# A change to a kernel

A Trainium2 kernel in Tile. Each change is traced through the code before it is run; then its result is given, and at the end why.

## The reference

~~~python
import numpy as np
import jax
import jax.numpy as jnp
def _softmax(x, axis=-1):
    return jax.nn.softmax(x, axis=axis)
def _gelu(x):
    return jax.nn.gelu(x, approximate=True)
def _silu(x):
    return jax.nn.silu(x)
def _sigmoid(x):
    return jax.nn.sigmoid(x)
def _layernorm(x, axis=-1, eps=1e-5):
    m = jnp.mean(x, axis=axis, keepdims=True)
    v = jnp.var(x, axis=axis, keepdims=True)
    return (x - m) / jnp.sqrt(v + eps)
def _scatter_add(tgt, idx, src, axis=0):
    return tgt.at[idx].add(src)
def _segment_sum(src, seg, n):
    return jax.ops.segment_sum(src, seg, n)
kernel_name = 'mk_conv_seq_d1_conv_nchw512_10f044'
def setup_inputs(seed: int = 0):
    np.random.seed(seed)
    _w = jnp.asarray
    def _rec_inputs():
        import jax
        import jax.numpy as jnp
        _gk = jax.random.key(seed)
        x = 7.22e-05 + 1 * jax.random.normal(jax.random.fold_in(_gk, 1), (16, 512, 32, 32), jnp.float32)
        return x
    x = _rec_inputs()
    def _L0_conv_setup():
        import jax, jax.numpy as jnp
        import numpy as np
        NUM_HEADS = 4
        NUM_GROUPS = 8
        EPS = 1e-05
        key = jax.random.key(seed)
        ks = jax.random.split(key, 4)
        b, c, h, w = (16, 512, 32, 32)
        x = jax.random.normal(ks[0], (b, c, h, w), dtype=jnp.float32)
        norm_gamma = jnp.ones((c,), dtype=jnp.float32)
        norm_beta = jnp.zeros((c,), dtype=jnp.float32)
        qkv_w = jax.random.normal(ks[1], (3 * c, c), dtype=jnp.float32) * c ** (-0.5)
        qkv_b = jnp.zeros((3 * c,), dtype=jnp.float32)
        proj_w = jax.random.normal(ks[2], (c, c), dtype=jnp.float32) * c ** (-0.5)
        proj_b = jnp.zeros((c,), dtype=jnp.float32)
        return {'x': x, 'norm_gamma': norm_gamma, 'norm_beta': norm_beta, 'qkv_w': qkv_w, 'qkv_b': qkv_b, 'proj_w': proj_w, 'proj_b': proj_b}
    _L0_conv_all = _L0_conv_setup()
    _L0_conv_in = {k: v for k, v in _L0_conv_all.items() if k in ('norm_gamma', 'norm_beta', 'qkv_w', 'qkv_b', 'proj_w', 'proj_b', )}
    del _L0_conv_all
    return {
        "x": x,
        "L0_conv_norm_gamma": _L0_conv_in["norm_gamma"],
        "L0_conv_norm_beta": _L0_conv_in["norm_beta"],
        "L0_conv_qkv_w": _L0_conv_in["qkv_w"],
        "L0_conv_qkv_b": _L0_conv_in["qkv_b"],
        "L0_conv_proj_w": _L0_conv_in["proj_w"],
        "L0_conv_proj_b": _L0_conv_in["proj_b"],
    }
def reference(x, L0_conv_norm_gamma, L0_conv_norm_beta, L0_conv_qkv_w, L0_conv_qkv_b, L0_conv_proj_w, L0_conv_proj_b):
    import jax
    import jax.numpy as jnp
    def _L0_conv_ref(x, norm_gamma, norm_beta, qkv_w, qkv_b, proj_w, proj_b):
        import jax, jax.numpy as jnp
        import numpy as np
        NUM_HEADS = 4
        NUM_GROUPS = 8
        EPS = 1e-05
        b, c, h, w = x.shape
        nh = NUM_HEADS
        dh = c // nh
        n = h * w
        xg = x.reshape(b, NUM_GROUPS, -1)
        mu = jnp.mean(xg, axis=-1, keepdims=True)
        var = jnp.var(xg, axis=-1, keepdims=True)
        xn = ((xg - mu) * jax.lax.rsqrt(var + EPS)).reshape(b, c, h, w)
        xn = xn * norm_gamma[:, None, None] + norm_beta[:, None, None]
        qkv = jnp.einsum('oc,bchw->bohw', qkv_w, xn) + qkv_b[:, None, None]
        q, k, v = jnp.split(qkv, 3, axis=1)
        def to_heads(t):
            return t.reshape(b, nh, dh, n).transpose(0, 1, 3, 2)
        q, k, v = (to_heads(q), to_heads(k), to_heads(v))
        scale = dh ** (-0.5)
        attn = jax.nn.softmax(jnp.einsum('bhnd,bhmd->bhnm', q, k) * scale, axis=-1)
        out = jnp.einsum('bhnm,bhmd->bhnd', attn, v)
        out = out.transpose(0, 1, 3, 2).reshape(b, c, h, w)
        out = jnp.einsum('oc,bchw->bohw', proj_w, out) + proj_b[:, None, None]
        return x + out
    def _gn(v, G=32, eps=1e-5):
        B_, C_, H_, W_ = v.shape
        g = v.reshape(B_, G, C_ // G, H_, W_)
        m = jnp.mean(g, axis=(2, 3, 4), keepdims=True)
        s = jnp.var(g, axis=(2, 3, 4), keepdims=True)
        return ((g - m) / jnp.sqrt(s + eps)).reshape(v.shape)
    def _ln_c(v, eps=1e-6):
        m = jnp.mean(v, axis=1, keepdims=True)
        s = jnp.var(v, axis=1, keepdims=True)
        return (v - m) / jnp.sqrt(s + eps)
    def _ln_t(v, eps=1e-5):
        m = jnp.mean(v, axis=-1, keepdims=True)
        s = jnp.var(v, axis=-1, keepdims=True)
        return (v - m) / jnp.sqrt(s + eps)
    def _to_tokens(v):
        B_, C_, H_, W_ = v.shape
        return v.reshape(B_, C_, H_ * W_).transpose(0, 2, 1)
    def _from_tokens(t, like):
        B_, C_, H_, W_ = like.shape
        return t.transpose(0, 2, 1).reshape(B_, C_, H_, W_)
    x = _L0_conv_ref(x, L0_conv_norm_gamma, L0_conv_norm_beta, L0_conv_qkv_w, L0_conv_qkv_b, L0_conv_proj_w, L0_conv_proj_b)
    return x
~~~

## The kernel

This version passes the check below. Parts that the changes do not touch are left out, as marked.

~~~python
import math
from contextlib import ExitStack, nullcontext
import concourse.bass as bass
import concourse.tile as tile
from concourse import mybir
from concourse.bass import ds, ts
from concourse.masks import make_identity
from concourse._compat import with_exitstack
F32 = mybir.dt.float32
I32 = mybir.dt.int32
AF = mybir.ActivationFunctionType
ALU = mybir.AluOpType
AX = mybir.AxisListType
P = 128
HEADS = 4
# ... lines 16 to 21 left out
class Norm:
# ... lines 23 to 27 left out
    def chunk(self, mv, x, c):
        for step in self.chunk_steps(mv, x, c):
            step()
# ... lines 31 to 38 left out
    def group(self, mv, first=0):
        for step in self.group_steps(mv, first):
            step()
        return self.result
    def group_steps(self, mv, first=0, sign=1.0):
# ... lines 44 to 69 left out
    def shift(self, mu, sc, first=0):
# ... lines 71 to 84 left out
def attention_block(
    ctx: ExitStack,
    tc: tile.TileContext,
    x: bass.AP,
    gamma: bass.AP,
    beta: bass.AP,
    qkv_wT: bass.AP,
    qk_b: bass.AP,
    v_b: bass.AP,
    proj_wT: bass.AP,
    proj_b: bass.AP,
    out: bass.AP,
):
    nc = tc.nc
    B, C, N = x.shape
    NCC = C // P
    NH2 = N // HALF
    NB = N // P
    GC = C // GROUPS
    SCALE = 1.0 / math.sqrt(C // HEADS)
    assert C // HEADS == P and P % GC == 0 and GC % 32 == 0 and NCC == 4 and NH2 == 2
    dims = (B, C, N, NCC, NH2, NB, GC, SCALE)
    const = ctx.enter_context(tc.tile_pool(name="const", bufs=1))
    avg = const.tile([P, P], F32, name="avg")
    neghalf = const.tile([P, NCC], F32, name="neghalf")
    gamma_sb = const.tile([P, NCC], F32, name="gamma_sb")
    beta_sb = const.tile([P, NCC], F32, name="beta_sb")
    qkb_sb = const.tile([P, 2 * NCC], F32, name="qkb_sb")
    vb_sb = const.tile([P, NCC], F32, name="vb_sb")
    projb_sb = const.tile([P, NCC], F32, name="projb_sb")
    flag = const.tile([1, 1], I32, name="flag")
    consts = (avg, neghalf, gamma_sb, beta_sb, qkb_sb, vb_sb, projb_sb)
    sources = (gamma, beta, qkv_wT, qk_b, v_b, proj_wT, proj_b)
    with ExitStack() as fast:
        fast_path(fast, tc, x, sources, out, consts, flag, dims)
    redo = nc.values_load(flag[0:1, 0:1], min_val=0, max_val=1,
                          skip_runtime_bounds_check_because="a comparison's result: 0 or 1")
    with tc.If(redo > 0, label="redo"):
        with ExitStack() as general:
            general_path(general, tc, x, sources, out, consts, dims)
FACTORS = {
    1: ("a11", "b11"), 2: ("a12", "b21"), 3: ("s4", "b22"), 4: ("a22", "t4"),
    5: ("s1", "t1"), 6: ("s2", "t2"), 7: ("s3", "t3"),
}
SLOTS = {
    "a11": (0, 0), "a12": (0, 1), "s1": (0, 2), "s2": (0, 3),
    "a21": (1, 0), "s3": (1, 0), "a22": (1, 1), "s4": (1, 2),
}
PARTS = (4, 3)
KC = 2
Q = 256
OUTER = ((1, 5), (2, 6), (7, 4), (3,))
ORDER = (1, 2, 6, 5, 7, 4, 3)
THIRDS = ((7, 8), (5, 2), (3, 4), (0, 1), (11, 6), (13, 10), (9,), (14, 12))
W3 = 342
S3 = (0, 341, 682)
H3 = W3 // 2
RAW_B = {7: (0, 2), 8: (1, 0), 10: (1, 1), 13: (0, 1)}
RAW_A = {3: (1, 0), 4: (2, 1), 5: (2, 0), 9: (0, 1)}
FORMS_B = {
    1: ((5, "+", (0, 0), (0, 2)), (2, "+", (0, 2), (1, 0))),
    2: ((3, "-", (0, 0), (1, 0)), (4, "+", (1, 0), (1, 2))),
    3: ((0, "-", (1, 1), (1, 2)), (1, "-", 3, (0, 1))),
    4: ((11, "+", (0, 2), 0), (6, "-", (0, 2), (1, 2))),
    6: ((9, "+", 1, (1, 1)),),
    7: ((14, "-", (0, 0), (0, 1)), (12, "-", (0, 1), 11)),
}
FORMS_A = (
    (8, "+", (1, 0), (1, 1)), (2, "-", 8, (2, 1)), (7, "-", 2, (2, 0)),
    (13, "+", (0, 0), (1, 0)), (11, "-", 13, 7), (10, "+", (0, 1), (1, 1)),
    (0, "+", 10, 11), (6, "-", (2, 1), (1, 1)), (12, "+", (0, 0), (2, 0)),
    (14, "+", (0, 0), (0, 1)), (1, "-", (1, 0), (0, 1)),
)
PLACES = (
    (0, (0, 2)), (1, (0, 1)), (2, (0, 1)), (1, (0, 2)), (0, (1, 2)), (2, (0, 2)),
    (1, (1,)), (1, (0, 2)),
)
BIASED = {0: "-q-v", 2: "v", 3: "v", 5: "k+v", 12: "k-v", 14: "q+v"}
# ... lines 163 to 170 stand in the diff
FIRST_UNITS = (
    1, 0, 1, 1, 1, 2, 1, 2, 2, 1, 1, 2, 3, 2, 3, 3, 2, 2, 3, 4, 3, 4, 4, 3, 3, 4, 4, 4, 4,
)
def fast_path(ctx, tc, x, sources, out, consts, flag, dims):
    nc = tc.nc
    B, C, N, NCC, NH2, NB, GC, SCALE = dims
    gamma, beta, qkv_wT, qk_b, v_b, proj_wT, proj_b = sources
    avg, neghalf, gamma_sb, beta_sb, qkb_sb, vb_sb, projb_sb = consts
    HC = C // 2
    PAIRS = HEADS // 2
    DRAM, PSUM = bass.MemoryType.DRAM, bass.MemoryType.PSUM
    one = ctx.enter_context(tc.tile_pool(name="one", bufs=1))
    wpool = ctx.enter_context(tc.tile_pool(name="w", bufs=2))
    xpool = ctx.enter_context(tc.tile_pool(name="x", bufs=1))
    tpool = ctx.enter_context(tc.tile_pool(name="t", bufs=1))
    rpool = ctx.enter_context(tc.tile_pool(name="r", bufs=1))
    qkpool = ctx.enter_context(tc.tile_pool(name="qk", bufs=PAIRS))
    vpool = ctx.enter_context(tc.tile_pool(name="v", bufs=3))
    opool = ctx.enter_context(tc.tile_pool(name="o", bufs=HEADS + 2))
    ppool = ctx.enter_context(tc.tile_pool(name="p", bufs=3))
    lpool = ctx.enter_context(tc.tile_pool(name="l", bufs=1))
    upool = ctx.enter_context(tc.tile_pool(name="u", bufs=2))
    ypool = ctx.enter_context(tc.tile_pool(name="y", bufs=2))
    gn = ctx.enter_context(tc.tile_pool(name="gn", bufs=2))
    dpool = ctx.enter_context(tc.tile_pool(name="rows", bufs=4, space=DRAM))
    kept = ctx.enter_context(tc.tile_pool(name="kept", bufs=1, space=DRAM))
    ps_s = ctx.enter_context(tc.tile_pool(name="ps_s", bufs=2, space=PSUM))
    ps_o = ctx.enter_context(tc.tile_pool(name="ps_o", bufs=1, space=PSUM))
    ps_a = ctx.enter_context(tc.tile_pool(name="ps_a", bufs=2, space=PSUM))
    opening_banks = ExitStack()
    banks = {"first": opening_banks.enter_context(
        tc.tile_pool(name="ps_y", bufs=2, space=PSUM)
    )}
    def other_banks():
        opening_banks.close()
        banks["own"] = ctx.enter_context(tc.tile_pool(name="ps_z", bufs=1, space=PSUM))
    spans = one.tile([BLK, B * HEADS], F32, name="spans")
    ones = one.tile([BLK, 1], F32, name="ones")
    table = one.tile([P, 2, BLK], F32, name="table")
    xs, xb, vs, qs, ks, os_, ob = {}, {}, {}, {}, {}, {}, {}
    mvs, scaled, xw, qw = {}, {}, {}, {}
    old = min(OLD, B)
    every_x = xpool.tile([P, NCC * N], F32, tag="x", name="x")
    def load_x(b, chunks=range(NCC)):
        for c in chunks:
            if b not in xw:
                xw[b] = every_x
            xs[b, c] = xw[b][:, ts(c, N)]
            for half in range(NH2 if b == 0 else 1):
                i = ts(half, HALF) if b == 0 else ds(0, N)
                eng = nc.gpsimd if b > 0 else nc.scalar if half == 1 else nc.sync
                dma = eng.dma_start(xs[b, c][:, i], x[b, ts(c, P), i])
                if b > 0:
                    tc.keep_in_program_order(dma)
    home = {
        h: tpool.tile([P, 4, HALF], F32, tag=f"home{h}", name=f"home_{h}") for h in "AB"
    }
    load_x(0)
    primer = one.tile([BLK, 1], F32, name="primer")
    nc.gpsimd.memset(ones, 1.0)
    nc.scalar.activation(primer, ones, AF.Exp)
    nc.vector.memset(avg, 0.0)
    for g in range(P // GC):
        nc.vector.memset(avg[ts(g, GC), ts(g, GC)], 1.0 / GC)
    nc.vector.memset(neghalf, -0.5)
    nc.gpsimd.memset(table, 0.0)
    for t, src in ((gamma_sb, gamma), (beta_sb, beta)):
        nc.gpsimd.dma_start(t, src)
    norm = Norm(nc, gn, ps_o, avg, neghalf, gamma_sb, beta_sb, NCC, N, ("o0", "o1"))
    def stats_steps(b, c):
        mean, spread_ = table[:, 0, c : c + 1], table[:, 1, c : c + 1]
        t = {}
        def first():
            if b == 1 and c < KC:
                if c == 0:
                    beside["junk"] = opool.tile([P, N], F32, tag="o", name="junk_1")
                t["junk"] = beside["junk"]
            else:
                t["junk"] = lpool.tile(
                    [P, N], F32, tag="rinv" if b > old and c < NCC - 1 else "tt",
# ... lines 251 to 264 left out
    def stats_group(b):
# ... lines 266 to 289 left out
        def part(n, step):
            with tc.issue_after(added[b - 1, 1, n].ins), tc.high_priority(2 * URGENT):
                step()
        first, second = (2, 3) if b == 1 else (3, 4) if b <= old else (2, 2)
# ... lines 294 to 352 left out
    for site in (*range(PAIRS), "proj", "v"):
        for g, group in enumerate(OUTER):
            for t, m in enumerate(PARTS):
                store[site, g, t] = kept.tile(
                    [P, len(group), m, P], F32, name=f"kept_{site}_{g}_{t}"
                )
    def stage_blocks(site):
        raw = raw_blocks(site)
# ... lines 361 to 366 left out
        for n in names[:4]:
            load_block(st[n].rearrange("p (s d) -> p s d", d=P), raw[n])
# ... lines 369 to 372 left out
    def group_weights(site, g, first):
        group = OUTER[g]
        n = len(group)
# ... lines 376 to 387 left out
        st, raw = stage[site], raw_blocks(site)
        for i, p in enumerate(group):
            name = FACTORS[p][0]
            for t in range(2):
                rows = w[t][:, i, 0:2, :]
                flat = rows.rearrange("p s d -> p (s d)")
                if name in raw:
                    nc.sync.dma_start(
                        rows, raw[name][:, ts(t, P)].rearrange("(k p) d -> p k d", p=P)
# ... lines 397 to 429 left out
        first = 0
# ... lines 431 to 551 left out
    def two_levels(name, site, b, blocks, finish, sums="make", homes="BBBB", prepare=None):
# ... lines 553 to 604 left out
        def group_units(g):
            group = OUTER[g]
            n = len(group)
# ... lines 608 to 630 left out
            def out_(which, a, c=None):
# ... lines 632 to 639 left out
                else:
                    if g == 0:
                        turns = b < old and (b > 0 or site not in range(PAIRS))
                        turns = turns and (site != "proj" or b + 1 < old)
# ... lines 644 to 662 left out
            def empty(dst, src, row):
# ... lines 664 to 667 left out
                if not prepare or not any(f in BIASED_PROJ for f in group):
                    nc.scalar.copy(dst, src)
                    return
                for i, f in enumerate(group):
# ... lines 672 to 683 left out
            def unit(*steps):
                def one():
                    for f in steps:
# ... lines 687 to 692 left out
            def end():
                combine(g)
                if g == len(OUTER) - 1:
                    with placed():
                        run(pending)
                    pending.clear()
# ... lines 699 to 737 left out
        def combine(g):
# ... lines 739 to 762 left out
            elif g == 3 and opening:
# ... lines 764 to 776 left out
                beside["second head"] = second_head
# ... lines 778 to 807 left out
            head_tiles(b, pair)
            i = of * HEADS + h
            return nc.vector.scalar_tensor_tensor(
                st[b, h][:, ts(half, HALF)], a, qkb_sb[:, i : i + 1], c, ALU.add, ALU.add
            )
        return two_levels(
            f"qk_{b}_{pair}", pair, b, lambda: xb[b], finish,
            "make" if pair or b == 0 else "keep",
            "ABBB" if pair else "ABAB" if b > 0 else "BCBC",
        )
    def v_units(b, jj):
        def mm(acc, i, first):
            wi, bn = wv[FACTORS[i][0]], FACTORS[i][1]
            for k in range(KC):
                for g in range(2):
                    ins = nc.tensor.matmul(
                        acc[:, ts(g, HC)], xb[b][bn][k][:, ts(2 * jj + g, P)], wi[:, k, :],
                        start=(first and g == 0 and k == 0), stop=(k == KC - 1),
                        skip_group_check=True,
                    )
                    if first and i != 2:
                        tc.keep_in_program_order(ins)
                    run(between.pop((jj, i, 2 * k + g), ()))
        def out_(which, a, c=None):
            pair, half = int(which[1]) - 1, int(which[2]) - 1
            if (b, pair) not in vs:
                vs[b, pair] = vpool.tile([P, 2, NB, P], F32, tag="v", name=f"v_{b}_{pair}")
            j = half * (NB // 2) + 2 * jj
            dst = vs[b, pair][:, :, j : j + 2, :].rearrange("p h j d -> p j h d")
            def view(t):
                return t.rearrange("p (j h d) -> p j h d", j=2, h=2)
            if c is None:
                nc.scalar.copy(dst, view(a))
            else:
                nc.vector.tensor_add(dst, view(a), view(c))
        return strassen(f"v_{b}_{jj}", mm, out_, upper_first=True)
    def v_groups(b):
        rows = {}
        def finish(which, h, a, c):
            pair, half = int(which[1]) - 1, int(which[2]) - 1
            if h == 0:
                rows["to"] = ypool.tile(
                    [P, KC, HALF], F32, tag="y", name=f"vt_{b}_{pair}_{half}"
                )
            t = c if which == "c22" else a
            i = 2 * pair + h
            nc.vector.scalar_tensor_tensor(t, a, vb_sb[:, i : i + 1], c, ALU.add, ALU.add)
            turn_v(b, pair, half, h, t, rows["to"][:, h], rows)
        return two_levels(f"v_{b}", "v", b, lambda: xb[b], finish, "load", "ABAB")
    def turn_v(b, pair, half, h, t, u, rows):
        n = P // BLK
        to = u.rearrange("p (q i j) -> p j q i", q=n, i=BLK)
        of = t.rearrange("p (j q i) -> p j q i", q=n, i=BLK)
        for k in range(HALF // P):
            nc.vector.transpose(to[:, k], of[:, k])
        if h == 0:
            rows[half] = dpool.tile(
                [2 * P, HALF], F32, tag="v", name=f"vd_{b}_{pair}_{half}"
            )
        nc.gpsimd.dma_start(rows[half][ts(h, P), :], u)
        if h == 1:
            read_v(b, pair, half, rows[half])
    def read_v(b, pair, half, rows):
        n = P // BLK
        if (b, pair) not in vs:
            vs[b, pair] = vpool.tile(
                [P, NH2, 2, P, NB // NH2], F32, tag="v", name=f"v_{b}_{pair}"
            )
        for q in range(n):
            nc.gpsimd.dma_start(
                vs[b, pair][ts(q, BLK), half].rearrange(
                    "m h (k i) j -> m (h k) (i j)", k=n
                ),
                rows.rearrange("(k m) (q e) -> q m k e", m=BLK, q=n)[q],
            )
    def wide_x(b, r, n):
        return xw[b][:, ts(r, KC * N)].rearrange("p (k n) -> p k n", k=KC)[
            :, :, ds(S3[n], W3)
        ]
    def thirds(b):
        first = b == old
        R, forms, made, sums, wts = {}, {}, {}, {}, {}
        pending, waiting = [], []
        late["heads"] = False
        late["reads"] = []
        count = len(THIRDS)
        def parts(G):
            return divmod(G, count)
        def size(G):
            return len(THIRDS[G % count])
        def block(G, i, r, ch):
            f = THIRDS[G % count][i]
            if f in RAW_B:
                return xw[b][:, ds(raw_at(f, r, ch), H3)]
            return forms[G][:, r, i, ts(ch, H3)]
        def raw_at(f, r, ch):
            row, n = RAW_B[f]
            return (KC * row + r) * N + S3[n] + ch * H3
        def all_blocks(G, r, ch):
            group = THIRDS[G % count]
            if group[0] in RAW_B:
                first_, last_ = (raw_at(f, r, ch) for f in group)
                d = last_ - first_
                begin = min(first_, NCC * N - 2 * d)
                assert begin >= 0 and first_ - begin + H3 <= d
                return xw[b][:, ds(begin, 2 * d)].rearrange(
                    "p (i q) -> p i q", q=d
                )[:, :, ds(first_ - begin, H3)]
            return forms[G][:, r, : size(G), ts(ch, H3)]
        def make_forms(G):
            p, g = parts(G)
            if g not in FORMS_B:
                return
            n = size(G)
            forms[G] = tpool.tile([P, KC, 2, W3], F32, tag="f", bufs=3, name=f"f_{b}_{G}")
            def of(what):
                return wide_x(b, *what) if isinstance(what, tuple) else made[what]
            for i, (f, op, a, c) in enumerate(FORMS_B[g]):
                made[f] = forms[G][:, :, i, :]
                eng = nc.vector
                (eng.tensor_add if op == "+" else eng.tensor_sub)(made[f], of(a), of(c))
        def sum_tile(G, m):
            k = int(m[1]) - 1
            n = size(G)
            if (G, "all") not in sums:
                t = home_c if HOMES[G] == "C" else home[HOMES[G]].rearrange("p m q -> p (m q)")
                sums[G, "all"] = t[:, : 4 * n * H3].rearrange("p (m i q) -> p m i q", m=4, q=H3)
            sums[G, m] = sums[G, "all"][:, k]
            return sums[G, m]
        def make_sum(G, m):
            p, g = parts(G)
            if p:
                return
            n = size(G)
            to = sum_tile(G, m)
            a, c = {
                "t1": ("b12", "b11"), "t2": ("b22", "t1"), "t3": ("t2", "b11"),
                "t4": ("b21", "t2"),
            }[m]
            def of(what):
                if what[0] == "t":
                    return sums[G, what]
                return all_blocks(G, int(what[1]) - 1, int(what[2]) - 1)
            with ExitStack() as order:
                if G == 0 and m in ("t1", "t2"):
                    order.enter_context(tc.issue_after(added[b - 1, 1, NB - 1].ins))
                    order.enter_context(tc.high_priority(URGENT))
                nc.vector.tensor_sub(to, of(a), of(c))
            if m in ("t2", "t4"):
                i = 2 * (m == "t4")
                t = dpool.tile(
                    [P, 2, n, H3], F32, tag=f"{m}_{g}_", bufs=1, name=f"kept3_{m}_{g}"
                )
                inner_kept[b, g, m] = t
                nc.gpsimd.dma_start(t, sums[G, "all"][:, i : i + 2])
        def load_sum(G, m):
            g = G % count
            for k in range(4):
                sum_tile(G, f"t{k + 1}")
            i = 2 * (m == "t4")
            nc.sync.dma_start(sums[G, "all"][:, i : i + 2], inner_kept[b, g, m])
        def load_weights(G, t):
            p, g = parts(G)
            m, n = PARTS[t], size(G)
            wts[G, t] = wpool.tile([P, 2, m, P], F32, tag=f"w{t}", name=f"w{t}_{b}_{G}")
            if first and G not in EARLY:
                load_quads(p, g, t, wts[G, t], nc.sync)
            else:
                nc.sync.dma_start(wts[G, t][:, :n], store3[p, g, t])
        def sum_weights(G):
            p, g = parts(G)
            if first and G not in EARLY:
                w = [wts[G, t] for t in range(2)]
                with tc.issue_after(late["third"].ins), tc.high_priority(URGENT):
                    inner_weights(w, size(G), ("s1",))
        def more_weights(G):
            if first and G not in EARLY:
                w = [wts[G, t] for t in range(2)]
                with tc.high_priority(URGENT):
                    behind(added[max(added)], lambda: inner_weights(w, size(G), ("s3",)))
        def keep_weights(G, t):
            p, g = parts(G)
            if first and G not in EARLY:
                nc.sync.dma_start(store3[p, g, t], wts[G, t][:, : size(G)])
        def evict(dst, src, row, G):
            p, g = parts(G)
            n = size(G)
            group = THIRDS[g]
            dst, src = (
                t if t.ndim == 3 else t.rearrange("p (i q) -> p i q", q=H3) for t in (dst, src)
            )
            if not any(f in BIASED for f in group):
                nc.scalar.copy(dst, src)
                return
            for i, f in enumerate(group):
                if f not in BIASED:
                    nc.scalar.copy(dst[:, i, :], src[:, i, :])
                    continue
                nc.scalar.activation(
                    dst[:, i, :], src[:, i, :], AF.Identity, bias=column(BIASED[f], p, row)
                )
        def column(what, p, row):
            k = KC * p + row
            return biases[what][:, k : k + 1]
        where_is = {}
        def reserve(G):
            g = G % count
            i, slots = PLACES[g]
            for f, s in zip(THIRDS[g], slots):
                assert (i, s) not in where_is.values(), (G, f, where_is)
                where_is[f] = i, s
        def at(f, row=None):
            i, s = where_is[f]
            return R[i][:, s] if row is None else R[i][:, s, row, :]
        def group_units(G):
            p, g = parts(G)
            n = size(G)
            group = THIRDS[g]
            def mm(acc, j, start):
                an, bn = FACTORS[j]
                t, slot = SLOTS[an]
                for i in range(n):
                    moving = sums[G, bn][:, i, :] if bn[0] == "t" else block(
                        G, i, int(bn[1]) - 1, int(bn[2]) - 1
                    )
                    latest["product"] = nc.tensor.matmul(
                        acc[:, ts(i, H3)], wts[G, t][:, i, slot, :], moving,
                        start=(start and i == 0), stop=True, skip_group_check=True,
                    )
            def out_(which, a, c=None):
                row, half = int(which[1]) - 1, int(which[2]) - 1
                i, slots = PLACES[g]
                if which == "c11":
                    while pending and pending[0][0] <= G - 2:
                        pending.pop(0)[1]()
                    reserve(G)
                if i not in R:
                    R[i] = rpool.tile([P, 3, 2, W3], F32, tag=f"r{i}", name=f"r3_{b}_{i}")
                step = slots[-1] - slots[0] if n > 1 else 1
                dst = R[i][:, slots[0] : slots[-1] + 1 : step, row, ts(half, H3)]
                def view(t):
                    return t[:, : n * H3].rearrange("p (i q) -> p i q", q=H3)
                with tc.high_priority(URGENT):
                    if c is None:
                        evict(dst, view(a), row, G)
                    else:
                        out = nc.vector.tensor_add(dst, view(a), view(c))
                        if which == "c22":
                            late["third"] = out
            us = strassen(
                f"t_{b}_{G}", mm, out_, n * H3,
                copy=lambda dst, src, row: evict(dst, src, row, G), seeded=True,
            )
            def before(k):
                def after_(H, kk, f, *args):
                    if H < 2 * count and k == kk:
                        f(H, *args)
                if G == 0 and k == 0:
                    load_weights(0, 0)
                    load_weights(0, 1)
                    make_sum(0, "t1")
                    make_sum(0, "t2")
                if G == 0 and k == 1:
                    make_sum(0, "t3")
                    make_sum(0, "t4")
                after_(G + 1, 0, load_weights, 0)
                after_(G + 1, 1 if first and G + 1 not in EARLY else 3, load_weights, 1)
                after_(G, 1, sum_weights)
                after_(G, 2, more_weights)
                after_(G, 3, keep_weights, 0)
                after_(G, 5, keep_weights, 1)
                after_(G + 1, 1, make_forms)
                after_(G + 1, 2, make_sum, "t1")
                after_(G + 1, 3, make_sum, "t2")
                after_(G + 1, 4, make_sum, "t3")
                after_(G + 1, 5, make_sum, "t4")
                H = FOLLOWS.get(G)
                if H is not None:
                    for hh in H:
                        for kk, m in ((4, "t2"), (6, "t4")):
                            after_(hh, kk, load_sum, m)
            def unit(k):
                def one():
                    before(k)
                    us[k]()
                    if k == len(us) - 1:
                        combine(G)
                    if pending:
                        pending.pop(0)[1]()
                    if waiting and late["heads"]:
                        run(waiting)
                        waiting.clear()
                    if G == 2 * count - 1 and k == len(us) - 1:
                        late["tail"] = [f for _, f in pending]
                        pending.clear()
                return one
            return [unit(k) for k in range(len(us))]
        def turn_part(p, h, part):
            half, q = divmod(part, 2)
            if (p, half) not in turned:
                turned[p, half] = [
                    ypool.tile([P, KC, HALF], F32, tag="y", name=f"vu_{b}_{p}_{half}"), 0
                ]
            u = turned[p, half][0]
            n = P // BLK
            to = u[:, h].rearrange("p (q i j) -> p j q i", q=n, i=BLK)[:, ds(2 * q, 2)]
            of = made["vt"][:, h, ts(part, Q)].rearrange("p (j q i) -> p j q i", q=n, i=BLK)
            for k in range(2):
                nc.vector.transpose(to[:, k], of[:, k])
            turned[p, half][1] += 1
            if turned[p, half][1] < 2 * KC:
                return
            rows = dpool.tile([2 * P, HALF], F32, tag="v", name=f"vd_{b}_{p}_{half}")
            nc.gpsimd.dma_start(rows.rearrange("(h p) e -> p h e", h=KC), u)
            def back():
                read_v(b, p, half, rows)
            if p == 0:
                back()
            else:
                late["reads"].append(back)
        turned = {}
        def combine(G):
            p, g = parts(G)
            def free(*fs):
                for f in fs:
                    del where_is[f]
            def op(add, o, i, j, frees=()):
                def one():
                    a, c = at(i), at(j)
                    (nc.vector.tensor_add if add else nc.vector.tensor_sub)(at(o), a, c)
                    free(*frees)
                pending.append((G, one))
            def final(m, n, add, i, j, frees=()):
                def qk():
                    head_tiles(b, p)
                    dst = qw[b, p][m // 2][:, :, ds(S3[n], W3)]
                    (nc.vector.tensor_add if add else nc.vector.tensor_sub)(dst, at(i), at(j))
                    free(*frees)
                def q_or_k():
                    if p == 0 or late["heads"]:
                        qk()
                    else:
                        waiting.append(qk)
                def v():
                    if "vt" not in made:
                        made["vt"] = vpool.tile([P, KC, N], F32, tag="v", name=f"vt_{b}")
                    (nc.vector.tensor_add if add else nc.vector.tensor_sub)(
                        made["vt"][:, :, ds(S3[n], W3)], at(i), at(j)
# ... lines 1156 to 1235 left out
    def take(where):
# ... lines 1237 to 1244 left out
        builder.clear()
# ... lines 1246 to 1260 left out
            def of(what):
                return quads(2 * what[0] + what[1]) if isinstance(what, tuple) else made[what]
            for f, op, a, e in FORMS_A[first:last]:
                eng = nc.vector
                made[f] = slot(f)
                (eng.tensor_add if op == "+" else eng.tensor_sub)(made[f], of(a), of(e))
        def send(first, last):
            for i in (first, first + 4):
                e = min(last, i + 4 if i == first else last)
                t = builder["tiles"][2 if i % 6 == 0 else 1]
                t = t[:, : e - i] if i % 6 == 0 else t[:, ds(2, e - i)]
                nc.sync.dma_start(forms_kept[p, c][:, i:e], t)
        def send_raw():
            for f, n in ((9, 2), (4, 1), (5, 1)):
                m, k = RAW_A[f]
                t = builder["tiles"][(2 * m + k) // 4]
                nc.sync.dma_start(
                    forms_kept[p, c][:, ds(kept_a.index(f), n)],
                    t[:, ds((2 * m + k) % 4, n)],
                )
        def first_sends():
            send(0, 6)
            send_raw()
        return (
            load, lambda: behind(added[max(added)], lambda: add(0, 3)),
            lambda: behind(added[max(added)], lambda: add(3, 6)),
            first_sends,
            lambda: behind(added[max(added)], lambda: add(6, 9)),
            lambda: behind(added[max(added)], lambda: add(9, 11)), lambda: send(6, 11),
        )
    def load_quads(p, g, c, w, eng):
        at = [kept_a.index(f) for f in THIRDS[g]]
        if len(at) == 2 and at[1] == at[0] + 1:
            eng.dma_start(w[:, :, 0:2, :], forms_kept[p, c][:, ds(at[0], 2)])
            return
        for i, k in enumerate(at):
            eng.dma_start(w[:, i, 0:2, :], forms_kept[p, c][:, k])
    def inner_weights(w, n, which=("s1", "s3")):
        def of(m):
            t, s = SLOTS[m]
            return w[t][:, :n, s, :]
        if "s1" in which:
            nc.vector.tensor_add(of("s1"), of("a21"), of("a22"))
        if "s3" in which:
            nc.vector.tensor_sub(of("s3"), of("a11"), of("a21"))
        if "s1" in which:
            nc.vector.tensor_sub(of("s2"), of("s1"), of("a11"))
        if "s3" in which:
            nc.vector.tensor_sub(of("s4"), of("a12"), of("s2"))
    def inner_steps(p, g, turn):
        n = len(THIRDS[g])
        w = {}
        def load():
            for t, m in enumerate(PARTS):
                flat = builder["tiles"][2 if t else turn].rearrange("p s k d -> p (s k d)")
                w[t] = flat[:, : 2 * m * P].rearrange("p (i s d) -> p i s d", i=2, s=m)
            for c in range(2):
                load_quads(p, g, c, w[c], nc.sync)
        def make():
            inner_weights(w, n)
        def send():
            for t in range(2):
                nc.sync.dma_start(store3[p, g, t], w[t][:, :n])
        return load, make, send
    extras = {}
    def lay_builder():
        def at(head, half, step):
            s, h = divmod(half + 16 * head, 2)
            extras.setdefault((s, h), []).append(step)
        if old == B:
            return
        at(HEADS, 4, lambda: behind(added[max(added)], sum_biases))
        chunks = [(p, c) for p in range(PAIRS) for c in range(2)]
        groups = [divmod(G, len(THIRDS)) for G in EARLY]
        turn = 0
        for head, tasks in BUILD:
            for what, half in tasks:
                if what == "clear":
# ... lines 1339 to 1345 stand in the diff
                    turn = 1 - turn
                    at(head, half, load)
                    at(head, half + 3, lambda make=make: behind(added[max(added)], make))
                    at(head, half + 3, send)
                else:
                    at(head, half, lambda what=what: take(what))
        assert not chunks
        assert not groups
    def v_block(b, h, j):
        v, n = vs[b, h // 2], NB // NH2
        return v[:, h % 2, j, :] if b == 0 else v[:, j // n, h % 2, :, j % n]
    def proj_groups(b):
        ys = {}
        def place(which):
            row, half = int(which[1]) - 1, int(which[2]) - 1
            return lambda t: t[b, ts(row, KC * P), ts(half, HALF)].rearrange(
                "(r p) n -> p r n", p=P
            )
        def prepare(which):
            own = which == "c12"
            t = ys[which] = own_t4(f"y_{b}_{which}") if own else ypool.tile(
                [P, KC, HALF], F32, tag="y", name=f"y_{b}_{which}"
            )
            eng = nc.sync if own else nc.gpsimd
            dma = eng.dma_start(t, place(which)(x))
            tc.add_manual_dep(
                dma.ins, last_eviction[b].ins.name,
                mybir.DependencyInfo(
                    mybir.DependencyClass.Sync, mybir.DependencyReason.DATA
                ),
                reason="residual",
            )
        def finish(which, a, c):
            t = ys[which]
            if c is None:
                nc.vector.tensor_add(t, a, t)
                return
            nc.vector.tensor_add(t, t, c)
            latest["sent"] = nc.gpsimd.dma_start(place(which)(out), t)
        return two_levels(
            f"pp_{b}", "proj", b, lambda: ob[b], finish,
            homes="BFBF" if b + 1 >= old else "BBBB", prepare=prepare,
        )
    ps, tot, po, rinv, last_eviction = {}, {}, {}, {}, {}
    inverse, rows_of, added, exps = {}, {}, {}, {}
    steps = B * HEADS * NB
    def where(s):
        bh, j = divmod(s, NB)
        return (*divmod(bh, HEADS), j)
    def scores(s, half):
        if (s, half) == (1, 0):
            return
        score(s, half)
        if s + half == 0:
            score(1, 0)
    def score(s, half):
        b, h, j = where(s)
        sc = ps_s.tile([P, HALF], F32, tag="s", name=f"s_{s}_{half}")
        with tc.issue_after(latest["product"].ins) if s + half == 0 else nullcontext():
            latest["score"] = nc.tensor.matmul(
                sc, ks[b, h][:, ts(j, P)], qs[b, h][:, ts(half, HALF)], start=True, stop=True
            )
        if half == 0:
            ps[s] = ppool.tile([P, N], F32, tag="p", name=f"p_{s}")
        with tc.high_priority(URGENT):
            exps[s] = nc.scalar.activation(ps[s][:, ts(half, HALF)], sc, AF.Exp, scale=SCALE)
        if not (h == 1 and j == 6 and 0 < b < B - 1):
            running_sum(s, half)
    def running_sum(s, half):
        b, h, j = where(s)
        by_half = b == B - 1
        i = ts(half, HALF) if by_half else ds(0, N)
        if j == 0 or (half == 0 and not by_half):
            return
        if j == 1:
            if (b, h) not in tot:
                tot[b, h] = lpool.tile([P, N], F32, tag="tot", name=f"tot_{b}_{h}")
            nc.vector.tensor_add(tot[b, h][:, i], ps[s - 1][:, i], ps[s][:, i])
# ... lines 1424 to 1462 left out
    def spread_inverse(b, h, step):
        if step == 0:
# ... lines 1465 to 1522 left out
    def staggered(lists, starts=None):
        starts = starts or (0, 4, 8, 16)[: len(lists)]
        at = [(a + i, g, u) for g, (a, us) in enumerate(zip(starts, lists))
# ... lines 1526 to 1587 left out
        def mm(acc, r, p, first, ks=range(KC), columns=slice(None)):
# ... lines 1589 to 1679 left out
    def plan_head(b, h):
        plan = [[] for _ in range(NB)]
        halfway.clear()
# ... lines 1683 to 1688 left out
        if h == 0:
            if b > 0:
                if b < old:
# ... lines 1692 to 1695 left out
                if old <= b < B - 1:
                    plan[5].append(lambda: load_x(b + 1, range(NCC)))
            else:
                products(plan, staggered(next_qk.pop(), (0, 4, 8, 12)), 0)
                plan[1].append(beside["second head"])
                plan[3].append(lambda: load_x(1, range(KC)))
                for c in range(KC):
                    for half, step in enumerate(stats_steps(1, c)):
                        plan[4 + 2 * c].append(lambda step=step: behind_exp(step))
        elif h == 1:
# ... lines 1706 to 1712 left out
            else:
                chunks = range(NCC) if b > 0 else range(KC, NCC)
                if b < old:
# ... lines 1716 to 1719 left out
                if b >= old:
                    for c in chunks:
                        for i, step in enumerate(stats_steps(b + 1, c)):
                            at = (0, 1, 2, 2, 3, 4, 4, 5)[2 * c + i]
                            add_at(plan, at, lambda step=step: behind_exp(step))
# ... lines 1725 to 1734 left out
                elif b >= old:
# ... lines 1736 to 1740 left out
                for r in range(2):
# ... lines 1742 to 1745 left out
                    if b >= old:
# ... lines 1747 to 1754 left out
                if b + 1 < old:
# ... lines 1756 to 1778 left out
        elif b + 1 >= old:
# ... lines 1780 to 1808 left out
    def open_image(units):
# ... lines 1810 to 1875 left out
        def stats_on_vector(c):
            st = gn.tile([P, NH2, 6], F32, tag="st", name=f"st_{c}")
            steps = [
# ... lines 1879 to 1881 left out
            steps.append(lambda: pin(
                dve.bn_aggr(mvs[0][:, c, :], st.rearrange("p h s -> p (h s)"))
            ))
            return steps, st[:, 0, 1:2]
# ... lines 1886 to 1902 left out
        steps, pivot = stats_on_vector(0)
        run(steps[:1])
        upper.pivot(0, pivot)
        run(steps[1:])
        warm(3, "warm_1")
        upper.about_on_scalar(0)
        steps, pivot = stats_on_vector(1)
        run(steps[:1])
        upper.pivot(1, pivot)
        warm(4, "warm_2")
        run(steps[1:])
# ... lines 1914 to 1933 left out
        steps, pivot = stats_on_vector(NCC - 1)
        run(steps)
        xb[0] = halves([xs[0, c] for c in range(NCC)], "x")
        bl = xb[0]
        def urgent(step, *args):
            with tc.high_priority(URGENT):
                step(*args)
# ... lines 1941 to 1988 left out
    for s in range(steps + 1):
        units = []
        if s < steps:
# ... lines 1992 to 1998 left out
            if j == NB - 1 and h == 2 and b + 1 < old:
# ... lines 2000 to 2002 left out
        if NB < s < steps and s % NB == 1:
            denominators(*where(s - 2)[:2])
        for half in range(NH2):
            if s < steps:
# ... lines 2007 to 2010 left out
                if half == 1 and j == (5 if (b, h) == (old, 0) else 4) and s > NB:
# ... lines 2012 to 2021 left out
            if halfway and s < steps:
# ... lines 2023 to 2032 left out
        if s < steps and h == 1 and j == 6 and 0 < b < B - 1:
# ... lines 2034 to 2039 left out
def general_path(ctx, tc, x, sources, out, consts, dims):
# ... lines 2041 to 2063 left out
    with tc.For_i(0, B, 1) as b:
# ... lines 2065 to 2073 left out
        mu, sc = norm.group(mv)
# ... lines 2075 to 2138 left out
def kernel(**inputs):
# ... lines 2140 to 2166 left out
    args.append(nc.dram_tensor("out_y", (b, c, h * w), F32, kind="ExternalOutput").ap())
# ... lines 2168 to 2171 left out
~~~

## The check

Each version is built for the chip and then run in the instruction-level simulator with its race detector on. The run must end, and the outputs must be finite and agree with the reference within bounds. A version can fail by a data race, a semaphore race, a deadlock, NaN or inf, wrong values, a read of memory that it has not written, or a refusal by the build. The simulator fills memory that was never written with NaN and refuses most reads of bytes that still belong to an earlier tile. Tile gives a tile its slot at its first write; tiles of one tag take their slots in the order in which the code first writes them, while other ready work may be reordered; a deadlock over slots is found when the kernel is built.

## Change 1, to the kernel above

~~~diff
--- before.py
+++ after.py
@@ -163,8 +163,8 @@
 BIASED_PROJ = {2: 0, 3: 0, 7: 1}
 HOMES = "ABABABCABABABACB"
 OLD = 2
-EARLY = (0, 1, 2, 3, 4)
-BUILD = ((2, (("o", 0), ("forms", 0), ("forms", 8))),(3, (("forms", 0), ("group", 8), ("clear", 12))),(4, (("v", 1), ("forms", 1), ("group", 8), ("group", 12))),(5, (("group", 0), ("group", 4), ("clear", 8))))
+EARLY = (0, 1, 2, 3, 4, 10)
+BUILD = ((2, (("o", 0), ("forms", 0), ("forms", 8))),(3, (("forms", 0), ("group", 6), ("group", 9), ("group", 12), ("clear", 15))),(4, (("v", 1), ("forms", 1), ("group", 10), ("group", 14))),(5, (("group", 2), ("clear", 6))))
 FOLLOWS = {
     5: (8,), 7: (9,), 8: (10,), 9: (11,), 10: (12,), 11: (13,), 12: (14, 15),
 }
@@ -1339,7 +1339,7 @@
                     at(head, half, builder.clear)
                 elif what == "forms":
                     steps = form_steps(*chunks.pop(0))
-                    for i, step in zip((0, 2, 3, 4, 5, 6, 7), steps):
+                    for i, step in zip((0, 2, 3, 4, 5, 6, 7) if head < 4 else (0, 4, 5, 6, 7, 8, 9), steps):
                         at(head, half + i, step)
                 elif what == "group":
                     load, make, send = inner_steps(*groups.pop(0), turn)
~~~

### Trace

1. Hunk 1 alters three things. `EARLY` gains 10. `BUILD` head 3 now has groups at halves 6, 9 and 12 with a clear at 15. Head 4 has forms at 1 and groups at 10 and 14, and head 5 has a group at 2 and a clear at 6. These touch `builder["tiles"]` (three SBUF tiles used as scratch) and the DRAM `forms_kept` and `store3`. Hunk 2 alters the offsets of the seven form steps: heads below 4 keep (0, 2, 3, 4, 5, 6, 7), and head 4 uses (0, 4, 5, 6, 7, 8, 9). No pool, shape or PSUM bank changes.

2. Do the lists run out exactly, as `assert not chunks` and `assert not groups` demand? Forms: two in head 2, one in head 3, one in head 4, so four, against two pairs times two chunks. Groups: 3 + 2 + 1 = 6, against six `EARLY` entries. Both asserts hold.

3. Is G = 10 available when loaded? `divmod(10, 8)` gives (1, 2), and `THIRDS[2]` is (3, 4). Both are raw blocks, stored by `send_raw` inside `first_sends`. Chunk (1, 0) reaches that step at head 3 half 4 and chunk (1, 1) at head 4 half 1 + 6 = 7. The sixth group loads at head 5 half 2, later than both. Its `send` to `store3[1, 2, t]` is at head 5 half 5. `make_sum(0, "t1")` for image 2 is placed behind `added[b - 1, 1, NB - 1]`, the end of global head 5, so G = 10 reads `store3` later still. That entry has a writer first.

4. Head 4 by hand: form steps fall at halves 1, 5, 6, 7, 8, 9, 10, so `send(6, 11)` is at 10. The group's load is also at 10, but `at` appends the form step to that key first. The load therefore follows the send in the program. The next load, at 14, follows the previous make and send at 13. The last group makes and sends at head 5 half 5, and the clear is at 6. Head 4 is ordered.

5. Head 3 by hand. Chunk (1, 0) has its load at 0, `add(0, 3)` at 2, `add(3, 6)` at 3, `first_sends` at 4, `add(6, 9)` at 5, `add(9, 11)` at 6 and `send(6, 11)` at 7. The first group has its load at 6 and its make and send at 9. Question: does the load at 6 touch what the send at 7 still has to read?

6. The send reads, for i = 6, `builder["tiles"][2]` with `t[:, : e - i]`, slots 0 to 3, because `i % 6 == 0`. With KC = 2 and P = 128 a slot is 256 columns. The group's load takes `flat = builder["tiles"][2 if t else turn]`, so w[1] also lies in tile 2, as `(i s d)` with s = 3. For group (0, 0), `THIRDS[0]` = (7, 8) is written through `w[:, i, 0:2, :]`: columns 0..255 for i = 0 and 384..639 for i = 1.

7. Those columns are all of slot 0, the upper half of slot 1 and the lower half of slot 2. By `order_a`, entries 6, 7 and 8 are forms 6, 14 and 12, made at halves 5 and 6. At half 7 `nc.sync.dma_start(forms_kept[p, c][:, i:e], t)` therefore stores pair 0's blocks for forms 7 and 8 of chunk 1 in the entries of pair 1, chunk 0.

8. Does an ordering save it? Tile's tracking keeps program order between overlapping accesses: the load waits for the adds, and the send waits for the load. Hence there is no race, but the overwritten values are exactly what the send gets. Could the load at 6 also spoil the raw inputs of `add(9, 11)` in tile 0? No; the add stands first in that key.

9. Are the damaged entries used? `load_quads` for p = 1 reads forms 11/6 and 14/12 in groups 4 and 7, that is G = 12 and 15. None of these is in `EARLY`, so each loads `forms_kept[1, 0]` and then saves the result by `keep_weights`. Images from `old` = 2 on thus get wrong q, k and v for heads 2 and 3. The data are finite weights, written bytes, so neither NaN nor an unwritten read follows.

10. The remaining loads in head 3: at 9 and 12 each follows the preceding group's make and send in the same key, with `turn` flipping 0, 1, 0. The clear at 15 follows the last send. The lines that run `extras` and the body of `take` are left out; halves 6 and 7 are distinct keys (s, 0) and (s, 1).

11. Weighing: the premature load at head 3 half 6 is certain on every schedule and ordered, so it gives corrupted weights, not a race or a hang. The products no longer cancel, and the affected heads go wrong in 14 of 16 images. The residual dilutes the error, which leaves a little room under unseen bounds. The forecast is wrong values.

Verdict before the run: it gives wrong values (chance of passing: 5 in 100).

### Result

The version produced NaN or inf.

~~~text
NonfiniteError: dt.float32@s_82_1_4120_set:[[512, 128], [1, 512]]_acted has 6 nonfinite elements, 0.0091552734375%
~~~

## Trying a fix

Step 7 found the fault. In s_82_1, step 82 is image 2, head 2, key block 2, half 1: pair 1, whose forms were overwritten. Six of 65536 values (0.00916%) suggest exp overflow, which step 9 missed. The repair must put `send(6, 11)` before the group's load.

~~~diff
--- before.py
+++ after.py
@@ -1340,5 +1340,5 @@
                 elif what == "forms":
                     steps = form_steps(*chunks.pop(0))
-                    for i, step in zip((0, 2, 3, 4, 5, 6, 7) if head < 4 else (0, 4, 5, 6, 7, 8, 9), steps):
+                    for i, step in zip((0, 2, 3, 4, 5, 6, 6) if head < 4 else (0, 4, 5, 6, 7, 8, 9), steps):
                         at(head, half + i, step)
                 elif what == "group":
~~~

The send now joins half 6, behind `add(9, 11)` and ahead of the group's load, because `at` appends the form steps first. Tile makes the send wait for the adds and the load wait for the send. Head 2's sends move to halves 6 and 14, still before the next loads. No tile, clear or count changes, so a slot deadlock is unlikely; values hidden behind the overflow in the new entry 10 remain the main risk. Chance of passing: 88 in 100.

The patched version passed the check.

The pass confirms that the send has to precede the group's load; the patched version was not run on a chip. The argument takes it that the steps in `extras` run in the order of their keys, and within a key in the order of `at`; the lines that run them are left out. The patch cures the fault: the send reads its forms before they are overwritten, and entry 10 of `EARLY` and all of the new `BUILD` stay. It gives up one half between `add(9, 11)` and `send(6, 11)`, in head 2 too, where nothing reloads the tiles before half 8.

## Why change 1 failed

The deciding rule comes from the code: bytes of a scratch tile must not be refilled before the send that reads them. Tile keeps overlapping accesses in program order, so it preserves a wrong order too. Before the change, head 3's first group loaded at half 8, after the send at 7. A chip would store the same wrong weights, since the program itself orders the load first (not run).

The trace in hindsight. Steps 5 to 8 reach the cause, and their columns recount correctly. The false step is the end of 9: "The data are finite weights, written bytes, so neither NaN nor an unwritten read follows." It rules out NaN but leaves inf unexamined, and step 11 built "wrong values" on it. The wrong q and k were never followed into `score`. There the printed line `exps[s] = nc.scalar.activation(ps[s][:, ts(half, HALF)], sc, AF.Exp, scale=SCALE)` has no bias and no running maximum. A score that no longer comes from cancelling products can exceed the range of an fp32 exponential, and here the run stopped at nonfinite elements of that activation. The dilution by the residual weighed in step 11 was thus beside the point.

Step 9 also goes too wide with "heads 2 and 3": `load_quads` puts `forms_kept[1, 0]` in `w[0]`, which holds `a11` and `a12`, the row of head 2. `inner_weights` makes its sums from the same wrong blocks, so by the products in `FACTORS` they cancel out of head 3's row up to rounding (the body of `strassen` is left out). G = 10 in `EARLY`, cleared in step 3, does not account for the message: the patched version keeps it and passes.

To carry over. When a scratch tile's refill is moved earlier in a schedule, compare its place in program order, also within one half, with that of the last read of the bytes it overwrites. If wrong weights result, follow them through any exponential taken without a maximum before choosing between wrong values and inf.
